# A change to a kernel

A Trainium2 kernel in Tile for eight cores. Each change is traced through the code before it is run; then its result is given, and at the end why.

## The inputs

From the reference program:

~~~python
kernel_name = 'mk_perceiver_d1_seqx_r2_4ba89f'
~~~

The reference program's inputs, by name, type and shape, before any split over the cores:

~~~text
x: bfloat16 [2, 512, 512]
ctx_1024: bfloat16 [2, 8192, 512]
L0_attn_Wq: bfloat16 [512, 512]
L0_attn_Wkv: bfloat16 [512, 128]
L0_attn_Wo: bfloat16 [512, 512]
L0_attn_norm_w: bfloat16 [512]
L0_attn_norm_b: bfloat16 [512]
L0_attn_out_norm_w: bfloat16 [512]
L0_attn_out_norm_b: bfloat16 [512]
L0_ffn_router_w: bfloat16 [8, 512]
L0_ffn_w_gate: bfloat16 [8, 1024, 512]
L0_ffn_w_up: bfloat16 [8, 1024, 512]
L0_ffn_w_down: bfloat16 [8, 512, 1024]
~~~

## The kernel

This version passes the check below.

~~~python
import concourse.bass as bass
from concourse import mybir
F32 = mybir.dt.float32
F16 = mybir.dt.float16
BF16 = mybir.dt.bfloat16
U32 = mybir.dt.uint32
ACT = mybir.ActivationFunctionType
ALU = mybir.AluOpType
AX = mybir.AxisListType
GROUPS = [list(range(8))]
EPS = 1e-5
NF = 8
def input_shard_spec():
    al = ("core_a", "core_b", "hbm")
    return {
        "ctx_1024": (None, al, None),
        "L0_ffn_w_gate": (None, al, None),
        "L0_ffn_w_up": (None, al, None),
        "L0_ffn_w_down": (None, None, al),
    }
def kernel(tc, ins, outs):
    nc = tc.nc
    x, ctx = ins["x"], ins["ctx_1024"]
    out = outs[0]
    pe, dve, act, pool = nc.tensor, nc.vector, nc.scalar, nc.gpsimd
    with (
        tc.sbuf_pool(name="cst", bufs=1) as cst,
        tc.sbuf_pool(name="wk", bufs=2) as wk,
        tc.sbuf_pool(name="sm", bufs=2) as sm,
        tc.psum_pool(name="ps", bufs=1) as ps,
    ):
        def G():
            return ps.tile([128, 512], F32, name="g", bufs=3)
        def PO():
            return ps.tile([128, 512], F32, name="po", bufs=2)
        def RT(shape=(128, 512), dt=F32):
            return ps.tile(list(shape), dt, name="r", bufs=2)
        def MT(shape=(128, 512), dt=F32):
            return ps.tile(list(shape), dt, name="m", bufs=1)
        xn = [cst.tile([128, 4, 512], BF16, name=f"xn{b}") for b in range(2)]
        cn = [[cst.tile([128, 4, 512], BF16, name=f"cn{b}{c}") for c in range(2)] for b in range(2)]
        ctxT = [[cst.tile([128, 4, 512], BF16, name=f"ctxT{c}" if b == 0 else f"ctxT1{c}") for c in range(2)] for b in range(2)]
        for k in range(4):
            nc.sync.dma_start(out=xn[0][:, k, :], in_=x[0, k * 128:(k + 1) * 128, :])
        def load_ctxT(b, c):
            nc.sync.dma_start_transpose(out=ctxT[b][c][:], in_=ctx[b, c * 512:(c + 1) * 512, :])
        def load_cn(b, c):
            nc.sync.dma_start(out=cn[b][c][:],
                              in_=ctx[b, c * 512:(c + 1) * 512, :].rearrange("(k p) d -> p k d", p=128))
        for c in range(2):
            load_ctxT(0, c)
            load_cn(0, c)
        load_ctxT(1, 0)
        load_ctxT(1, 1)
        warm = cst.tile([128, 512], BF16, name="warm")
        dve.memset(warm[:], 0.0)
        idb = cst.tile([128, 128], BF16, name="idb")
        idf = cst.tile([128, 128], F32, name="idf")
        for t in (idb, idf):
            pool.memset(t[:], 1.0)
            pool.affine_select(out=t[:], in_=t[:], compare_op=ALU.is_equal, fill=0.0, base=0,
                               pattern=[[-1, 128]], channel_multiplier=1)
        mhalf = cst.tile([128, 4], F32, name="mhalf")
        pool.memset(mhalf[:], -0.5)
        idh = cst.tile([128, 128], F16, name="idh")
        pool.tensor_copy(out=idh[:], in_=idf[:])
        onesf = cst.tile([128, 128], F32, name="onesf")
        pool.memset(onesf[:], 1.0)
        onesh = cst.tile([64, 128], F16, name="onesh")
        pool.memset(onesh[:], 1.0)
        nw = cst.tile([128, 4], F32, name="nw")
        nb = cst.tile([128, 4], F32, name="nb")
        rwT = cst.tile([128, 4, 8], F32, name="rwT")
        csr = cst.tile([128, 8], F32, name="csr")
        def warmup(n):
            t = G()
            for i in range(n):
                pe.matmul(t[:], warm[:, 0:128], warm[:], start=True, stop=True)
        def stats(src, eps1, mul, n):
            st = sm.tile([64, 6], F32, name="st" + n)
            dve.bn_stats(out=st[:], in_=src)
            mv = sm.tile([64, 2], F32, name="mv" + n)
            dve.bn_aggr(out=mv[:], in_=st[:])
            r = sm.tile([64, 1], F32, name="r" + n)
            dve.tensor_scalar(out=r[:], in0=mv[:, 1:2], scalar1=mul, scalar2=eps1, op0=ALU.mult, op1=ALU.add)
            pool.tensor_tensor(out=r[:], in0=r[:], in1=mhalf[0:64, 0:1], op=ALU.pow)
            return mv, r
        recv = [cst.tile([128, 4, 512], F32, name=f"recv{b}") for b in range(2)]
        kva = [cst.tile([68, 4, 8, 16], F16, name=f"kva{b}") for b in range(2)]
        vv = [cst.tile([128, 4, 64], F16, name=f"vv{b}") for b in range(2)]
        hsa = [cst.tile([128, 8, 4, 64], BF16, name=f"hsa{b}") for b in range(2)]
        wba = [recv[b][:].rearrange("p a f -> p (a f)").bitcast(F16)
               .rearrange("p (r e t) -> p r e t", r=8, e=8) for b in range(2)]
        yr = [[cst.tile([128, 8, 2, 64], BF16, name=f"yr{b}{i}") for i in range(2)] for b in range(2)]
        fa = [[hsa[b][64 * i:64 * i + 64].rearrange("p r k t -> p r (k t)") for i in range(2)] for b in range(2)]
        ones_col = cst.tile([128, 1], F16, name="ones_col")
        pool.memset(ones_col[:], 1.0)
        for b in range(2):
            pool.memset(kva[b][64:68], 1.0)
        shared = [t[:] for t in recv + vv + hsa + yr[0] + yr[1]] + [t[0:64] for t in kva]
        xT = [cst.tile([128, 4, 512], BF16, name="xT", bufs=2) for b in range(2)]
        rbm = [cst.tile([128, 2, 512], F32, name=f"rbm{b}") for b in range(2)]
        def prep(b):
            for k in range(4):
                tp = (G if b == 0 else PO)() if False else ps.tile([128, 4, 128], BF16, name="r" if k % 2 else "po", bufs=2)
                for j in range(4):
                    pe.transpose(tp[:, j, :], xn[b][:, k, j * 128:(j + 1) * 128], idb[:])
                if b == 0 or k % 2 == 0:
                    act.copy(out=xT[b][:, :, k * 128:(k + 1) * 128], in_=tp[:])
                else:
                    dve.tensor_copy(out=xT[b][:, :, k * 128:(k + 1) * 128], in_=tp[:])
            mv4 = cst.tile([128, 4, 2], F32, name=f"mv4{b}")
            for k in range(4):
                st = sm.tile([128, 6], F32, name=f"sta{k}", bufs=2)
                dve.bn_stats(out=st[:], in_=xn[b][:, k, :])
                dve.bn_aggr(out=mv4[:, k, :], in_=st[:])
            rm = cst.tile([128, 4, 2], F32, name=f"rm{b}")
            dve.tensor_scalar(out=rm[:, :, 0], in0=mv4[:, :, 1], scalar1=EPS, scalar2=None, op0=ALU.add)
            pool.tensor_tensor(out=rm[:, :, 0], in0=rm[:, :, 0], in1=mhalf[:], op=ALU.pow)
            dve.tensor_tensor(out=rm[:, :, 1], in0=mv4[:, :, 0], in1=rm[:, :, 0], op=ALU.mult)
            for s in range(2):
                dg = wk.tile([128, 4, 128], F32, name="dg", bufs=1)
                (dve if b == 0 else pool).tensor_tensor(
                    out=dg[:], in0=idf[:].unsqueeze(1).broadcast_to((128, 4, 128)),
                    in1=rm[:, :, s].unsqueeze(2).broadcast_to((128, 4, 128)), op=ALU.mult)
                pb = ps.tile([128, 512], F32, name="r", bufs=2)
                pe.matmul(pb[:], onesf[:], dg[:].rearrange("p a b -> p (a b)"), start=True, stop=True)
                (act.copy if s else dve.tensor_copy)(out=rbm[b][:, s, :], in_=pb[:])
        def small_transposes():
            tp = MT((128, 2, 4), BF16)
            for i, nme in enumerate(("norm_w", "norm_b")):
                pe.transpose(tp[:, i, :], rows[nme][:], idb[:4, :4])
            dve.tensor_copy(out=nw[:], in_=tp[:, 0, :])
            dve.tensor_copy(out=nb[:], in_=tp[:, 1, :])
            tp = MT((128, 4, 8), BF16)
            for k in range(4):
                pe.transpose(tp[:, k, :], rw[:, k * 128:(k + 1) * 128], idb[:8, :8])
            dve.tensor_copy(out=rwT[:], in_=tp[:])
            pc = MT((128, 8))
            for k in range(4):
                pe.matmul(pc[:], onesf[:], rwT[:, k, :], start=(k == 0), stop=(k == 3))
            dve.tensor_copy(out=csr[:], in_=pc[:])
        def weight_transposes():
            n_ = 0
            for n in ("gate", "up", "down"):
                for e in range(8):
                    tp = ps.tile([128, 4, 128], BF16, name="g", bufs=3)
                    src = wnat[n, e // 4]
                    for j in range(4):
                        pe.transpose(tp[:, j, :], src[:, e % 4, j * 128:(j + 1) * 128], idb[:])
                    if n == "down":
                        o = wdT[e // 4][:, e % 4, :].rearrange("p (j f) -> p j f", j=4)
                    else:
                        o = (wgT if n == "gate" else wuT)[:, :, e * 128:(e + 1) * 128]
                    act.copy(out=o, in_=tp[:]) if n_ % 2 else dve.tensor_copy(out=o, in_=tp[:])
                    n_ += 1
        def gemms(cc, b, sems):
            hT = cst.tile([128, NF, 512], F16, name="hT", bufs=2)
            cs = cst.tile([128, NF], F32, name=f"cs{b}")
            po = {}
            def gemm2(k, f):
                if f == 0:
                    po[k] = PO()
                pe.matmul(po[k][:], hT[:, f, k * 128:(k + 1) * 128], cn[b][f // 4][:, f % 4, :], start=(f == 0), stop=(f == NF - 1))
            def send(k):
                pt = wk.tile([128, 512], F32, name=f"pt{k}", bufs=1)
                dve.scalar_tensor_tensor(out=pt[:], in0=xn[b][:, k, :], scalar=0.125, in1=po[k][:], op0=ALU.mult, op1=ALU.add)
                inc = cc.remote_dma_broadcast_einops(
                    recv[b][:, k, :], pt[:], remote_sem=sems[k], rearrange="R (S p) f -> S (R p) f")
                cc.wait_inc(sems[k], inc, acquire=[recv[b][:, k, :]])
            LAG = 3
            for f in range(NF):
                pg = G()
                for k in range(4):
                    pe.matmul(pg[:], ctxT[b][f // 4][:, k, (f % 4) * 128:(f % 4 + 1) * 128], xT[b][:, k, :],
                              start=(k == 0), stop=(k == 3))
                scr = wk.tile([128, 512], BF16, name="scr", bufs=2)
                act.activation(out=scr[:], in_=cn[b][f // 4][:, f % 4, :], func=ACT.Copy, scale=-1.0, accum_out=cs[:, f:f + 1])
                u = wk.tile([128, 512], F32, name="u", bufs=4)
                dve.tensor_tensor(out=u[:], in0=pg[:], in1=rbm[b][:, 0, :], op=ALU.mult)
                xx = wk.tile([128, 512], F16, name="xx", bufs=4)
                dve.scalar_tensor_tensor(out=xx[:], in0=rbm[b][:, 1, :], scalar=cs[:, f:f + 1], in1=u[:], op0=ALU.mult, op1=ALU.add)
                g = wk.tile([128, 512], F16, name="g", bufs=4)
                act.activation(out=g[:], in_=xx[:], func=ACT.Gelu_apprx_tanh)
                pool.tensor_tensor(out=hT[:, f, :], in0=g[:], in1=xx[:], op=ALU.mult)
                if f >= LAG:
                    for k in range(2):
                        gemm2(k, f - LAG)
            for k in range(2):
                for f in range(NF - LAG, NF):
                    gemm2(k, f)
                send(k)
            for k in range(2, 4):
                for f in range(NF):
                    gemm2(k, f)
                send(k)
        x2 = [cst.tile([64, 512], F32, name=f"x2{b}") for b in range(2)]
        def attention(cc, b, sems):
            nmd = cst.tile([128, 4, 4], F16, name=f"nmd{b}")
            pool.memset(nmd[:], 0.0)
            x1p = MT((64, 512))
            for k in range(4):
                pe.matmul(x1p[:], sel[:, k].rearrange("p a c -> p (a c)"), recv[b][:, k, :], start=(k == 0), stop=(k == 3))
            mv, r = stats(x1p[:], EPS * EPS, 1.0 + EPS, f"b{b}")
            z0 = wk.tile([64, 512], F16, name="z0", bufs=1)
            dve.tensor_scalar(out=z0[:], in0=x1p[:], scalar1=mv[:, 0:1], scalar2=r[:], op0=ALU.subtract, op1=ALU.mult)
            x1 = wk.tile([64, 512], F32, name="x1", bufs=1)
            act.copy(out=x1[:], in_=x1p[:])
            xb = wk.tile([64, 512], F32, name="xb", bufs=1)
            pool.tensor_tensor(out=xb[:], in0=x1[:], in1=onb[:], op=ALU.add)
            zT = wk.tile([128, 4, 64], F16, name="zT", bufs=1)
            tz = RT((128, 4, 64), F16)
            for k in range(4):
                pe.transpose(tz[:, k, :], z0[:, k * 128:(k + 1) * 128], idh[0:64, 0:64])
            for k in range(4):
                if k % 2 == 0:
                    dve.tensor_scalar(out=zT[:, k, :], in0=tz[:, k, :], scalar1=nw[:, k:k + 1], scalar2=nb[:, k:k + 1],
                                      op0=ALU.mult, op1=ALU.add)
                else:
                    act.activation(out=zT[:, k, :], in_=tz[:, k, :], func=ACT.Identity, scale=nw[:, k:k + 1],
                                   bias=nb[:, k:k + 1])
            pk = MT((64, 2, 64))
            for k in range(4):
                pe.matmul(pk[:, 0, :], wkv[:, k, 0:64], zT[:, k, :], start=(k == 0), stop=(k == 3))
            for k in range(4):
                pe.matmul(pk[:, 1, :], zT[:, k, :], wkv[:, k, 64:128], start=(k == 0), stop=(k == 3))
            kk = wk.tile([64, 64], F16, name="kk", bufs=1)
            act.copy(out=kk[:], in_=pk[:, 0, :])
            vk = wk.tile([64, 64], F16, name="vk", bufs=1)
            dve.tensor_copy(out=vk[:], in_=pk[:, 1, :])
            i0 = cc.remote_dma_broadcast_einops(kva[b][0:64], kk[:].rearrange("p (j t) -> p j t", j=4), remote_sem=sems[0], repeat="R p j t -> S p j R t")
            cc.wait_inc(sems[0], i0, acquire=[kva[b][0:64]])
            i1 = cc.remote_dma_broadcast_einops(vv[b][:], vk[:].rearrange_multi_partition("(j p) f -> j p f", j=4), remote_sem=sems[1],
                                                repeat="R j p f -> S (R p) j f")
            cc.wait_inc(sems[1], i1, acquire=[vv[b][:]])
            qTa = cst.tile([68, 8, 64], F16, name=f"qTa{b}")
            pq = RT((128, 4, 64))
            for c in range(4):
                for k in range(4):
                    pe.matmul(pq[:, c, :], wq[:, k, c * 128:(c + 1) * 128], zT[:, k, :], start=(k == 0), stop=(k == 3))
            dve.tensor_scalar(out=qTa[0:64, 0::2, :], in0=pq[0:64], scalar1=0.125, scalar2=None, op0=ALU.mult)
            act.activation(out=qTa[0:64, 1::2, :], in_=pq[64:128], func=ACT.Copy, scale=0.125)
            for hp in range(4):
                s = RT()
                pe.matmul(s[:], qTa[0:64, 2 * hp:2 * hp + 2, :].rearrange("p a t -> p (a t)"),
                          kva[b][0:64].rearrange("p j r t -> p (j r t)"), start=True, stop=True)
                dve.tensor_reduce(out=nmd[:, hp, hp:hp + 1], in_=s[:], axis=AX.X, op=ALU.max, negate=True)
            nmT = MT((4, 4, 128))
            for hp in range(4):
                pe.matmul(nmT[:, hp, :], nmd[:, hp, :], idh[:], start=True, stop=True)
            act.copy(out=qTa[64:68].rearrange("p (c a) t -> p c (a t)", c=4), in_=nmT[:])
            pav = MT((128, 4, 65))
            for j in range(4):
                st = RT()
                pe.matmul(st[:], kva[b][:, j].rearrange("p r t -> p (r t)"),
                          qTa[:].rearrange("p h t -> p (h t)"), start=True, stop=True)
                p = wk.tile([128, 512], F16, name="p", bufs=4)
                act.activation(out=p[:], in_=st[:], func=ACT.Exp)
                for hp in range(4):
                    pe.matmul(pav[:, hp, 0:64], p[:, hp * 128:(hp + 1) * 128], vv[b][:, j, :],
                              start=(j == 0 and hp == 0), stop=False, skip_group_check=True)
                    pe.matmul(pav[:, hp, 64:65], p[:, hp * 128:(hp + 1) * 128], ones_col[:],
                              start=False, stop=(j == 3 and hp == 3), skip_group_check=True)
            rl = sm.tile([128, 4], F32, name="rl")
            dve.reciprocal(out=rl[:], in_=pav[:, :, 64])
            on = wk.tile([128, 4, 64], F16, name="on", bufs=1)
            dve.tensor_tensor(out=on[:], in0=pav[:, :, 0:64], in1=rl[:].unsqueeze(2).broadcast_to((128, 4, 64)), op=ALU.mult)
            to = RT((64, 4, 128), F16)
            for hp in range(4):
                pe.transpose(to[:, hp, :], on[:, hp, :], idh[:])
            oT = wk.tile([128, 4, 64], F16, name="oT", bufs=1)
            dve.tensor_copy(out=oT[0:64], in_=to[:, :, 0:64])
            act.copy(out=oT[64:128], in_=to[:, :, 64:128])
            po = RT((64, 512))
            for c in range(4):
                pe.matmul(po[:], oT[:, c, :], wo[:, c, :], start=(c == 0), stop=(c == 3))
            mv, r = stats(po[:], EPS, 1.0, f"c{b}")
            t = wk.tile([64, 512], F32, name="t", bufs=1)
            dve.scalar_tensor_tensor(out=t[:], in0=po[:], scalar=mv[:, 0:1], in1=onw[:], op0=ALU.subtract, op1=ALU.mult)
            dve.scalar_tensor_tensor(out=x2[b][:], in0=t[:], scalar=r[:], in1=xb[:], op0=ALU.mult, op1=ALU.add)
        def router(cc, b, sems):
            th = MT((128, 4, 64))
            for k in range(4):
                pe.transpose(th[:, k, :], x2[b][:, k * 128:(k + 1) * 128], idf[0:64, 0:64])
            mv, r = stats(x2[b][:], EPS, 1.0, f"d{b}")
            hs = wk.tile([64, 512], BF16, name="hs", bufs=1)
            dve.tensor_scalar(out=hs[:], in0=x2[b][:], scalar1=mv[:, 0:1], scalar2=r[:], op0=ALU.subtract, op1=ALU.mult)
            x2T = wk.tile([128, 4, 64], F32, name="x2T", bufs=1)
            act.copy(out=x2T[:], in_=th[:])
            tb = RT((128, 4, 64), BF16)
            for k in range(4):
                pe.transpose(tb[:, k, :], hs[:, k * 128:(k + 1) * 128], idb[0:64, 0:64])
            hsb = wk.tile([128, 4, 64], BF16, name="hsb", bufs=1)
            act.copy(out=hsb[:], in_=tb[:])
            i0 = cc.remote_dma_broadcast_einops(hsa[b][:], hsb[:], remote_sem=sems[0], repeat="R p k t -> S p R k t")
            cc.wait_inc(sems[0], i0, acquire=[hsa[b][:]])
            pl = MT((64, 8))
            for k in range(4):
                pe.matmul(pl[:], x2T[:, k, :], rwT[:, k, :], start=(k == 0), stop=(k == 3))
            lg = sm.tile([64, 8], F32, name="lg")
            dve.scalar_tensor_tensor(out=lg[:], in0=csr[0:64], scalar=mv[:, 0:1], in1=pl[:], op0=ALU.mult, op1=ALU.subtract)
            dve.tensor_scalar(out=lg[:], in0=lg[:], scalar1=r[:], scalar2=-1.0, op0=ALU.mult, op1=ALU.mult)
            top = sm.tile([64, 8], F32, name="top")
            dve.max(out=top[:], in_=lg[:])
            ix = sm.tile([64, 8], U32, name="ix")
            dve.max_index(out=ix[:], in_max=top[:], in_values=lg[:])
            ixf = sm.tile([64, 2], F32, name="ixf")
            dve.tensor_copy(out=ixf[:], in_=ix[:, 0:2])
            S28 = (64, 2, 8)
            lg2 = lg[:].unsqueeze(1).broadcast_to(S28)
            tm2 = top[:, 0:2].unsqueeze(2).broadcast_to(S28)
            oh = sm.tile([64, 2, 8], F32, name="oh")
            dve.tensor_tensor(out=oh[:], in0=iota8[0:64].unsqueeze(1).broadcast_to(S28),
                              in1=ixf[:].unsqueeze(2).broadcast_to(S28), op=ALU.is_equal)
            d = sm.tile([64, 2, 8], F32, name="d")
            dve.tensor_tensor(out=d[:], in0=lg2, in1=tm2, op=ALU.subtract)
            e = sm.tile([64, 2, 8], F32, name="e")
            dve.tensor_scalar(out=e[:], in0=d[:], scalar1=0.0, scalar2=None, op0=ALU.min)
            act.activation(out=e[:], in_=e[:], func=ACT.Exp)
            fa_ = sm.tile([64, 2, 8], F32, name="fa_")
            dve.scalar_tensor_tensor(out=fa_[:], in0=lg2, scalar=-1.0, in1=tm2, op0=ALU.mult, op1=ALU.max)
            kp = sm.tile([64, 2, 8], F32, name="kp")
            dve.scalar_tensor_tensor(out=kp[:], in0=fa_[:], scalar=-0.02, in1=d[:], op0=ALU.mult, op1=ALU.is_le)
            dve.scalar_tensor_tensor(out=kp[:, 1], in0=oh[:, 0], scalar=1.0, in1=kp[:, 1], op0=ALU.is_lt, op1=ALU.mult)
            dve.tensor_tensor(out=e[:], in0=e[:], in1=kp[:], op=ALU.mult)
            sg = sm.tile([64, 2], F32, name="sg")
            dve.tensor_reduce(out=sg[:], in_=e[:], axis=AX.X, op=ALU.add)
            dve.tensor_scalar(out=sg[:], in0=sg[:], scalar1=2.0, scalar2=None, op0=ALU.mult)
            dve.reciprocal(out=sg[:], in_=sg[:])
            W = sm.tile([64, 8], F32, name="W")
            dve.tensor_scalar(out=W[:], in0=oh[:, 0], scalar1=sg[:, 0:1], scalar2=None, op0=ALU.mult)
            dve.scalar_tensor_tensor(out=W[:], in0=oh[:, 1], scalar=sg[:, 1:2], in1=W[:], op0=ALU.mult, op1=ALU.add)
            dw = wk.tile([64, 8, 64], F16, name="dw", bufs=1)
            dve.tensor_tensor(out=dw[:], in0=idh[0:64, 0:64].unsqueeze(1).broadcast_to((64, 8, 64)),
                              in1=W[:].unsqueeze(2).broadcast_to((64, 8, 64)), op=ALU.mult)
            pw = RT()
            pe.matmul(pw[:], onesh[:], dw[:].rearrange("p e t -> p (e t)"), start=True, stop=True)
            wb = wk.tile([128, 8, 64], F16, name="wb", bufs=1)
            act.copy(out=wb[:].rearrange("p e t -> p (e t)"), in_=pw[:])
            i1 = cc.remote_dma_broadcast_einops(wba[b], wb[:], remote_sem=sems[1], repeat="R p e t -> S p R e t")
            cc.wait_inc(sems[1], i1, acquire=[wba[b]])
        def moe(cc, b, sems):
            ha = cst.tile([128, 8, 512], BF16, name="hT", bufs=2)
            for e in range(8):
                pg, pu = G(), PO()
                for w_, p_ in ((wgT, pg), (wuT, pu)):
                    for k in range(4):
                        pe.matmul(p_[:].rearrange("p (r t) -> p r t", r=8), w_[:, k, e * 128:(e + 1) * 128],
                                  hsa[b][:, :, k, :], start=(k == 0), stop=(k == 3))
                th = wk.tile([128, 512], F32, name="th", bufs=2)
                act.activation(out=th[:], in_=pg[:], func=ACT.Tanh, scale=0.5)
                a = wk.tile([128, 512], F32, name="u", bufs=4)
                dve.scalar_tensor_tensor(out=a[:], in0=th[:], scalar=1.0, in1=pg[:], op0=ALU.add, op1=ALU.mult)
                m = wk.tile([128, 512], F32, name="m", bufs=2)
                dve.tensor_tensor(out=m[:], in0=a[:], in1=pu[:], op=ALU.mult)
                pool.tensor_tensor(out=ha[:, e, :].rearrange("p (r t) -> p r t", r=8), in0=m[:].rearrange("p (r t) -> p r t", r=8),
                                   in1=wba[b][:, :, e, :], op=ALU.mult)
            for i in range(2):
                ys = wk.tile([128, 8, 2, 64], BF16, name=f"ys{i}", bufs=1)
                for jj in range(2):
                    j = 2 * i + jj
                    py = (PO if j % 2 == 0 else G)()
                    for e in range(8):
                        pe.matmul(py[:], wdT[e // 4][:, e % 4, j * 128:(j + 1) * 128], ha[:, e, :], start=(e == 0), stop=(e == 7))
                    act.copy(out=ys[:, :, jj, :], in_=py[:].rearrange("p (r t) -> p r t", r=8))
                inc = cc.remote_dma_broadcast_einops(yr[b][i][:], ys[:], remote_sem=sems[i], rearrange="R p S j t -> S p R j t")
                cc.wait_inc(sems[i], inc, acquire=[yr[b][i][:]])
        ov = out.rearrange("b (k r i) d -> b k i r d", k=4, r=8)
        def home(cc, b, sems):
            for i in range(2):
                pz = RT((64, 256))
                for jj in range(2):
                    for R in range(8):
                        pe.matmul(pz[:, jj * 128:(jj + 1) * 128], yr[b][i][:, R, jj, :], idb[:], start=(R == 0), stop=(R == 7),
                                  skip_group_check=True)
                fo = wk.tile([64, 256], BF16, name=f"fo{i}", bufs=1)
                c_ = slice(i * 256, (i + 1) * 256)
                dve.tensor_tensor(out=fo[:], in0=pz[:], in1=x2[b][:, c_], op=ALU.add)
                inc = cc.remote_dma_broadcast_einops(fa[b][i], fo[:], remote_sem=sems[i], repeat="R p f -> S p R f")
                cc.wait_inc(sems[i], inc, acquire=[fa[b][i]])
                for k in range(4):
                    (nc.sync if k % 2 == 0 else nc.scalar).dma_start(out=ov[b, k][:, :, c_], in_=fa[b][i][k * 16:(k + 1) * 16])
        with tc.collective(replica_groups=GROUPS, shared_outs=shared, sems=24) as cc:
            S = list(cc.sems)
            for k in range(4):
                nc.sync.dma_start(out=xn[1][:, k, :], in_=x[1, k * 128:(k + 1) * 128, :])
            load_cn(1, 0)
            load_cn(1, 1)
            rows = {}
            for i, n in enumerate(["norm_w", "norm_b"]):
                t = cst.tile([4, 128], BF16, name=n + "r")
                nc.sync.dma_start(out=t[:], in_=ins["L0_attn_" + n].rearrange("(k p) -> k p", p=128))
                rows[n] = t
            rw = cst.tile([8, 512], BF16, name="rw")
            nc.sync.dma_start(out=rw[:], in_=ins["L0_ffn_router_w"][:, :])
            wkv = cst.tile([128, 4, 128], BF16, name="wkv")
            nc.sync.dma_start(out=wkv[:], in_=ins["L0_attn_Wkv"].rearrange("(k p) d -> p k d", p=128))
            wq = cst.tile([128, 4, 512], BF16, name="wq")
            nc.sync.dma_start(out=wq[:], in_=ins["L0_attn_Wq"].rearrange("(k p) d -> p k d", p=128))
            onw = cst.tile([64, 512], BF16, name="onw")
            nc.sync.dma_start(out=onw[:], in_=ins["L0_attn_out_norm_w"].rearrange("(o d) -> o d", o=1).broadcast_to((64, 512)))
            onb = cst.tile([64, 512], BF16, name="onb")
            nc.sync.dma_start(out=onb[:], in_=ins["L0_attn_out_norm_b"].rearrange("(o d) -> o d", o=1).broadcast_to((64, 512)))
            wo = cst.tile([128, 4, 512], BF16, name="wo")
            nc.sync.dma_start(out=wo[:], in_=ins["L0_attn_Wo"].rearrange("(k p) d -> p k d", p=128))
            warmup(5)
            prep(0)
            sel = cst.tile([128, 4, 4, 16], F32, name="sel")
            pool.memset(sel[:], 0.0)
            selm = cst.tile([128, 16], F32, name="selm")
            dve.tensor_reduce(out=selm[:], in_=idf[:].rearrange("p (r i) -> p i r", r=8), axis=AX.X, op=ALU.add)
            for k in range(4):
                pool.tensor_copy(out=sel[:, k, k, :], in_=selm[:])
            iota8 = cst.tile([128, 8], F32, name="iota8")
            pool.iota(iota8[:], pattern=[[1, 8]], base=0, channel_multiplier=0, allow_small_or_imprecise_dtypes=True)
            gemms(cc, 0, S[0:4])
            prep(1)
            small_transposes()
            attention(cc, 0, S[4:6])
            wnat = {}
            for n, tags in (("gate", ("ctxT0", "ctxT1")), ("up", ("cn00", "cn01")), ("down", ("xn0", "rbm0"))):
                for c in range(2):
                    t = cst.tile([128, 4, 512], BF16, name=tags[c])
                    for e in range(4):
                        w_ = ins["L0_ffn_w_" + n][c * 4 + e]
                        if n == "down":
                            nc.sync.dma_start(out=t[:, e, :].rearrange("p (j f) -> p j f", j=4),
                                              in_=w_.rearrange("(j p) f -> p j f", p=128))
                        else:
                            nc.sync.dma_start(out=t[:, e, :], in_=w_)
                    wnat[n, c] = t
            gemms(cc, 1, S[6:10])
            wdT = [cst.tile([128, 4, 512], BF16, name="xT", bufs=2) for i in range(2)]
            wgT = cst.tile([128, 4, 1024], BF16, name="wgT")
            wuT = cst.tile([128, 4, 1024], BF16, name="wuT")
            weight_transposes()
            with tc.high_priority():
                router(cc, 0, S[10:12])
            attention(cc, 1, S[12:14])
            router(cc, 1, S[14:16])
            moe(cc, 0, S[16:18])
            home(cc, 0, S[18:20])
            moe(cc, 1, S[20:22])
            home(cc, 1, S[22:24])
~~~

## The check

Each version is built for the chip and then run in the instruction-level simulator with its race detector on. The run must end, and the outputs must be finite and agree with the reference within bounds. A version can fail by a data race, a semaphore race, a deadlock, NaN or inf, wrong values, a read of memory that it has not written, or a refusal by the build. The simulator fills memory that was never written with NaN and refuses most reads of bytes that still belong to an earlier tile. Tile gives a tile its slot at its first write; tiles of one tag take their slots in the order in which the code first writes them, while other ready work may be reordered; a deadlock over slots is found when the kernel is built.

## Change 1, to the kernel above

~~~diff
--- before.py
+++ after.py
@@ -60,13 +60,11 @@
             pool.memset(t[:], 1.0)
             pool.affine_select(out=t[:], in_=t[:], compare_op=ALU.is_equal, fill=0.0, base=0,
                                pattern=[[-1, 128]], channel_multiplier=1)
-        mhalf = cst.tile([128, 4], F32, name="mhalf")
-        pool.memset(mhalf[:], -0.5)
         idh = cst.tile([128, 128], F16, name="idh")
         pool.tensor_copy(out=idh[:], in_=idf[:])
         onesf = cst.tile([128, 128], F32, name="onesf")
         pool.memset(onesf[:], 1.0)
-        onesh = cst.tile([64, 128], F16, name="onesh")
+        onesh = cst.tile([128, 128], F16, name="onesh")
         pool.memset(onesh[:], 1.0)
         nw = cst.tile([128, 4], F32, name="nw")
         nb = cst.tile([128, 4], F32, name="nb")
@@ -82,8 +80,10 @@
             mv = sm.tile([64, 2], F32, name="mv" + n)
             dve.bn_aggr(out=mv[:], in_=st[:])
             r = sm.tile([64, 1], F32, name="r" + n)
-            dve.tensor_scalar(out=r[:], in0=mv[:, 1:2], scalar1=mul, scalar2=eps1, op0=ALU.mult, op1=ALU.add)
-            pool.tensor_tensor(out=r[:], in0=r[:], in1=mhalf[0:64, 0:1], op=ALU.pow)
+            if mul != 1.0:
+                dve.tensor_scalar(out=r[:], in0=mv[:, 1:2], scalar1=mul, scalar2=None, op0=ALU.mult)
+            pool.tensor_scalar(out=r[:], in0=r[:] if mul != 1.0 else mv[:, 1:2], scalar1=eps1, scalar2=-0.5,
+                              op0=ALU.add, op1=ALU.pow)
             return mv, r
         recv = [cst.tile([128, 4, 512], F32, name=f"recv{b}") for b in range(2)]
         kva = [cst.tile([68, 4, 8, 16], F16, name=f"kva{b}") for b in range(2)]
@@ -100,32 +100,50 @@
         shared = [t[:] for t in recv + vv + hsa + yr[0] + yr[1]] + [t[0:64] for t in kva]
         xT = [cst.tile([128, 4, 512], BF16, name="xT", bufs=2) for b in range(2)]
         rbm = [cst.tile([128, 2, 512], F32, name=f"rbm{b}") for b in range(2)]
-        def prep(b):
-            for k in range(4):
-                tp = (G if b == 0 else PO)() if False else ps.tile([128, 4, 128], BF16, name="r" if k % 2 else "po", bufs=2)
-                for j in range(4):
-                    pe.transpose(tp[:, j, :], xn[b][:, k, j * 128:(j + 1) * 128], idb[:])
-                if b == 0 or k % 2 == 0:
-                    act.copy(out=xT[b][:, :, k * 128:(k + 1) * 128], in_=tp[:])
-                else:
-                    dve.tensor_copy(out=xT[b][:, :, k * 128:(k + 1) * 128], in_=tp[:])
+        def prep_x(b, k):
+            tp = ps.tile([128, 4, 128], BF16, name="r" if k % 2 or b else "po", bufs=2)
+            for j in range(4):
+                pe.transpose(tp[:, j, :], xn[b][:, k, j * 128:(j + 1) * 128], idb[:])
+            act.copy(out=xT[b][:, :, k * 128:(k + 1) * 128], in_=tp[:])
+        def prep_stats(b, rm):
             mv4 = cst.tile([128, 4, 2], F32, name=f"mv4{b}")
             for k in range(4):
                 st = sm.tile([128, 6], F32, name=f"sta{k}", bufs=2)
                 dve.bn_stats(out=st[:], in_=xn[b][:, k, :])
                 dve.bn_aggr(out=mv4[:, k, :], in_=st[:])
-            rm = cst.tile([128, 4, 2], F32, name=f"rm{b}")
-            dve.tensor_scalar(out=rm[:, :, 0], in0=mv4[:, :, 1], scalar1=EPS, scalar2=None, op0=ALU.add)
-            pool.tensor_tensor(out=rm[:, :, 0], in0=rm[:, :, 0], in1=mhalf[:], op=ALU.pow)
-            dve.tensor_tensor(out=rm[:, :, 1], in0=mv4[:, :, 0], in1=rm[:, :, 0], op=ALU.mult)
+            rf = cst.tile([128, 2, 4], F32, name=f"rf{b}")
+            pool.tensor_scalar(out=rf[:, 0, :], in0=mv4[:, :, 1], scalar1=EPS, scalar2=-0.5, op0=ALU.add, op1=ALU.pow)
+            dve.tensor_tensor(out=rf[:, 1, :], in0=mv4[:, :, 0], in1=rf[:, 0, :], op=ALU.mult)
+            dve.tensor_copy(out=rm[:, 0], in_=rf[:])
+            dve.tensor_tensor(out=rm[:, 1], in0=rf[:], in1=rm[:, 0], op=ALU.subtract)
+        def prep_diag(b, rm, s):
+            dg = []
+            for i in range(2):
+                t = wk.tile([128, 4, 128], F16, name="dg", bufs=4)
+                dve.tensor_tensor(out=t[:], in0=idh[:].unsqueeze(1).broadcast_to((128, 4, 128)),
+                                  in1=rm[:, i, s, :].unsqueeze(2).broadcast_to((128, 4, 128)), op=ALU.mult)
+                dg.append(t)
+            return dg
+        def prep_bc(b, s, dg):
+            pb = ps.tile([128, 512], F32, name="r", bufs=2)
+            for i in range(2):
+                pe.matmul(pb[:], onesh[:], dg[i][:].rearrange("p a b -> p (a b)"), start=(i == 0), stop=(i == 1))
+            (act.copy if s else dve.tensor_copy)(out=rbm[b][:, s, :], in_=pb[:])
+        def rm_tile(b):
+            return cst.tile([128, 2, 2, 4], F16, name=f"rm{b}")
+        def prep1():
+            rm = rm_tile(1)
+            prep_x(1, 0)
+            prep_x(1, 1)
+            yield 1
+            prep_x(1, 2)
+            prep_x(1, 3)
+            prep_stats(1, rm)
+            dg = [prep_diag(1, rm, s) for s in range(2)]
+            yield 8
             for s in range(2):
-                dg = wk.tile([128, 4, 128], F32, name="dg", bufs=1)
-                (dve if b == 0 else pool).tensor_tensor(
-                    out=dg[:], in0=idf[:].unsqueeze(1).broadcast_to((128, 4, 128)),
-                    in1=rm[:, :, s].unsqueeze(2).broadcast_to((128, 4, 128)), op=ALU.mult)
-                pb = ps.tile([128, 512], F32, name="r", bufs=2)
-                pe.matmul(pb[:], onesf[:], dg[:].rearrange("p a b -> p (a b)"), start=True, stop=True)
-                (act.copy if s else dve.tensor_copy)(out=rbm[b][:, s, :], in_=pb[:])
+                prep_bc(1, s, dg[s])
+            yield 0
         def small_transposes():
             tp = MT((128, 2, 4), BF16)
             for i, nme in enumerate(("norm_w", "norm_b")):
@@ -154,10 +172,12 @@
                         o = (wgT if n == "gate" else wuT)[:, :, e * 128:(e + 1) * 128]
                     act.copy(out=o, in_=tp[:]) if n_ % 2 else dve.tensor_copy(out=o, in_=tp[:])
                     n_ += 1
+                    yield
         def gemms(cc, b, sems):
             hT = cst.tile([128, NF, 512], F16, name="hT", bufs=2)
             cs = cst.tile([128, NF], F32, name=f"cs{b}")
             po = {}
+            later = []
             def gemm2(k, f):
                 if f == 0:
                     po[k] = PO()
@@ -174,33 +194,46 @@
                 for k in range(4):
                     pe.matmul(pg[:], ctxT[b][f // 4][:, k, (f % 4) * 128:(f % 4 + 1) * 128], xT[b][:, k, :],
                               start=(k == 0), stop=(k == 3))
-                scr = wk.tile([128, 512], BF16, name="scr", bufs=2)
+                    if k == 1:
+                        yield
+                scr = wk.tile([128, 512], BF16, name="scr", bufs=1)
                 act.activation(out=scr[:], in_=cn[b][f // 4][:, f % 4, :], func=ACT.Copy, scale=-1.0, accum_out=cs[:, f:f + 1])
+                if b == 0 and f == 1:
+                    for s in range(2):
+                        prep_bc(0, s, dg0[s])
                 u = wk.tile([128, 512], F32, name="u", bufs=4)
-                dve.tensor_tensor(out=u[:], in0=pg[:], in1=rbm[b][:, 0, :], op=ALU.mult)
                 xx = wk.tile([128, 512], F16, name="xx", bufs=4)
-                dve.scalar_tensor_tensor(out=xx[:], in0=rbm[b][:, 1, :], scalar=cs[:, f:f + 1], in1=u[:], op0=ALU.mult, op1=ALU.add)
                 g = wk.tile([128, 512], F16, name="g", bufs=4)
-                act.activation(out=g[:], in_=xx[:], func=ACT.Gelu_apprx_tanh)
-                pool.tensor_tensor(out=hT[:, f, :], in0=g[:], in1=xx[:], op=ALU.mult)
+                later.append((f, pg, u, xx, g))
+                if b == 1 or f >= 1:
+                    for (f_, pg_, u_, xx_, g_) in later:
+                        dve.tensor_tensor(out=u_[:], in0=pg_[:], in1=rbm[b][:, 0, :], op=ALU.mult)
+                        dve.scalar_tensor_tensor(out=xx_[:], in0=rbm[b][:, 1, :], scalar=cs[:, f_:f_ + 1], in1=u_[:],
+                                                 op0=ALU.mult, op1=ALU.add)
+                        act.activation(out=g_[:], in_=xx_[:], func=ACT.Gelu_apprx_tanh)
+                        pool.tensor_tensor(out=hT[:, f_, :], in0=g_[:], in1=xx_[:], op=ALU.mult)
+                    later.clear()
+                yield
                 if f >= LAG:
                     for k in range(2):
                         gemm2(k, f - LAG)
-            for k in range(2):
-                for f in range(NF - LAG, NF):
-                    gemm2(k, f)
-                send(k)
-            for k in range(2, 4):
-                for f in range(NF):
-                    gemm2(k, f)
-                send(k)
+                    yield
+            rest = [(k, f) for k in range(2) for f in range(NF - LAG, NF)] + [(k, f) for k in range(2, 4) for f in range(NF)]
+            for i, (k, f) in enumerate(rest):
+                gemm2(k, f)
+                if f == NF - 1:
+                    send(k)
+                if i % 2 == 1:
+                    yield
         x2 = [cst.tile([64, 512], F32, name=f"x2{b}") for b in range(2)]
         def attention(cc, b, sems):
             nmd = cst.tile([128, 4, 4], F16, name=f"nmd{b}")
             pool.memset(nmd[:], 0.0)
-            x1p = MT((64, 512))
+            x1p = MT((64, 512)) if b == 0 else ps.tile([64, 512], F32, name="po", bufs=2)
             for k in range(4):
                 pe.matmul(x1p[:], sel[:, k].rearrange("p a c -> p (a c)"), recv[b][:, k, :], start=(k == 0), stop=(k == 3))
+                if k >= 1 and k < 3:
+                    yield SUMGAP[b][k - 1]
             mv, r = stats(x1p[:], EPS * EPS, 1.0 + EPS, f"b{b}")
             z0 = wk.tile([64, 512], F16, name="z0", bufs=1)
             dve.tensor_scalar(out=z0[:], in0=x1p[:], scalar1=mv[:, 0:1], scalar2=r[:], op0=ALU.subtract, op1=ALU.mult)
@@ -209,6 +242,7 @@
             xb = wk.tile([64, 512], F32, name="xb", bufs=1)
             pool.tensor_tensor(out=xb[:], in0=x1[:], in1=onb[:], op=ALU.add)
             zT = wk.tile([128, 4, 64], F16, name="zT", bufs=1)
+            yield 4
             tz = RT((128, 4, 64), F16)
             for k in range(4):
                 pe.transpose(tz[:, k, :], z0[:, k * 128:(k + 1) * 128], idh[0:64, 0:64])
@@ -219,6 +253,7 @@
                 else:
                     act.activation(out=zT[:, k, :], in_=tz[:, k, :], func=ACT.Identity, scale=nw[:, k:k + 1],
                                    bias=nb[:, k:k + 1])
+            yield 2
             pk = MT((64, 2, 64))
             for k in range(4):
                 pe.matmul(pk[:, 0, :], wkv[:, k, 0:64], zT[:, k, :], start=(k == 0), stop=(k == 3))
@@ -240,37 +275,58 @@
                     pe.matmul(pq[:, c, :], wq[:, k, c * 128:(c + 1) * 128], zT[:, k, :], start=(k == 0), stop=(k == 3))
             dve.tensor_scalar(out=qTa[0:64, 0::2, :], in0=pq[0:64], scalar1=0.125, scalar2=None, op0=ALU.mult)
             act.activation(out=qTa[0:64, 1::2, :], in_=pq[64:128], func=ACT.Copy, scale=0.125)
+            yield 5
             for hp in range(4):
+                if hp == 2:
+                    yield 2
                 s = RT()
                 pe.matmul(s[:], qTa[0:64, 2 * hp:2 * hp + 2, :].rearrange("p a t -> p (a t)"),
                           kva[b][0:64].rearrange("p j r t -> p (j r t)"), start=True, stop=True)
                 dve.tensor_reduce(out=nmd[:, hp, hp:hp + 1], in_=s[:], axis=AX.X, op=ALU.max, negate=True)
+            yield 3
             nmT = MT((4, 4, 128))
             for hp in range(4):
                 pe.matmul(nmT[:, hp, :], nmd[:, hp, :], idh[:], start=True, stop=True)
             act.copy(out=qTa[64:68].rearrange("p (c a) t -> p c (a t)", c=4), in_=nmT[:])
+            yield 2
             pav = MT((128, 4, 65))
-            for j in range(4):
+            pj = []
+            def scores(j):
                 st = RT()
                 pe.matmul(st[:], kva[b][:, j].rearrange("p r t -> p (r t)"),
                           qTa[:].rearrange("p h t -> p (h t)"), start=True, stop=True)
                 p = wk.tile([128, 512], F16, name="p", bufs=4)
                 act.activation(out=p[:], in_=st[:], func=ACT.Exp)
+                pj.append(p)
+            def av(j):
                 for hp in range(4):
-                    pe.matmul(pav[:, hp, 0:64], p[:, hp * 128:(hp + 1) * 128], vv[b][:, j, :],
+                    pe.matmul(pav[:, hp, 0:64], pj[j][:, hp * 128:(hp + 1) * 128], vv[b][:, j, :],
                               start=(j == 0 and hp == 0), stop=False, skip_group_check=True)
-                    pe.matmul(pav[:, hp, 64:65], p[:, hp * 128:(hp + 1) * 128], ones_col[:],
+                    pe.matmul(pav[:, hp, 64:65], pj[j][:, hp * 128:(hp + 1) * 128], ones_col[:],
                               start=False, stop=(j == 3 and hp == 3), skip_group_check=True)
+            scores(0)
+            scores(1)
+            yield 2
+            scores(2)
+            scores(3)
+            av(0)
+            yield 2
+            av(1)
+            av(2)
+            yield 1
+            av(3)
             rl = sm.tile([128, 4], F32, name="rl")
             dve.reciprocal(out=rl[:], in_=pav[:, :, 64])
             on = wk.tile([128, 4, 64], F16, name="on", bufs=1)
             dve.tensor_tensor(out=on[:], in0=pav[:, :, 0:64], in1=rl[:].unsqueeze(2).broadcast_to((128, 4, 64)), op=ALU.mult)
+            yield 2
             to = RT((64, 4, 128), F16)
             for hp in range(4):
                 pe.transpose(to[:, hp, :], on[:, hp, :], idh[:])
             oT = wk.tile([128, 4, 64], F16, name="oT", bufs=1)
             dve.tensor_copy(out=oT[0:64], in_=to[:, :, 0:64])
             act.copy(out=oT[64:128], in_=to[:, :, 64:128])
+            yield 2
             po = RT((64, 512))
             for c in range(4):
                 pe.matmul(po[:], oT[:, c, :], wo[:, c, :], start=(c == 0), stop=(c == 3))
@@ -278,6 +334,7 @@
             t = wk.tile([64, 512], F32, name="t", bufs=1)
             dve.scalar_tensor_tensor(out=t[:], in0=po[:], scalar=mv[:, 0:1], in1=onw[:], op0=ALU.subtract, op1=ALU.mult)
             dve.scalar_tensor_tensor(out=x2[b][:], in0=t[:], scalar=r[:], in1=xb[:], op0=ALU.mult, op1=ALU.add)
+            yield 4
         def router(cc, b, sems):
             th = MT((128, 4, 64))
             for k in range(4):
@@ -287,6 +344,7 @@
             dve.tensor_scalar(out=hs[:], in0=x2[b][:], scalar1=mv[:, 0:1], scalar2=r[:], op0=ALU.subtract, op1=ALU.mult)
             x2T = wk.tile([128, 4, 64], F32, name="x2T", bufs=1)
             act.copy(out=x2T[:], in_=th[:])
+            yield 3
             tb = RT((128, 4, 64), BF16)
             for k in range(4):
                 pe.transpose(tb[:, k, :], hs[:, k * 128:(k + 1) * 128], idb[0:64, 0:64])
@@ -333,12 +391,14 @@
             dw = wk.tile([64, 8, 64], F16, name="dw", bufs=1)
             dve.tensor_tensor(out=dw[:], in0=idh[0:64, 0:64].unsqueeze(1).broadcast_to((64, 8, 64)),
                               in1=W[:].unsqueeze(2).broadcast_to((64, 8, 64)), op=ALU.mult)
+            yield 5
             pw = RT()
-            pe.matmul(pw[:], onesh[:], dw[:].rearrange("p e t -> p (e t)"), start=True, stop=True)
+            pe.matmul(pw[:], onesh[0:64, :], dw[:].rearrange("p e t -> p (e t)"), start=True, stop=True)
             wb = wk.tile([128, 8, 64], F16, name="wb", bufs=1)
             act.copy(out=wb[:].rearrange("p e t -> p (e t)"), in_=pw[:])
             i1 = cc.remote_dma_broadcast_einops(wba[b], wb[:], remote_sem=sems[1], repeat="R p e t -> S p R e t")
             cc.wait_inc(sems[1], i1, acquire=[wba[b]])
+            yield 0
         def moe(cc, b, sems):
             ha = cst.tile([128, 8, 512], BF16, name="hT", bufs=2)
             for e in range(8):
@@ -347,6 +407,8 @@
                     for k in range(4):
                         pe.matmul(p_[:].rearrange("p (r t) -> p r t", r=8), w_[:, k, e * 128:(e + 1) * 128],
                                   hsa[b][:, :, k, :], start=(k == 0), stop=(k == 3))
+                        if k % 2:
+                            yield
                 th = wk.tile([128, 512], F32, name="th", bufs=2)
                 act.activation(out=th[:], in_=pg[:], func=ACT.Tanh, scale=0.5)
                 a = wk.tile([128, 512], F32, name="u", bufs=4)
@@ -357,17 +419,26 @@
                                    in1=wba[b][:, :, e, :], op=ALU.mult)
             for i in range(2):
                 ys = wk.tile([128, 8, 2, 64], BF16, name=f"ys{i}", bufs=1)
-                for jj in range(2):
+                py = [PO(), G()]
+                def down(jj, e):
                     j = 2 * i + jj
-                    py = (PO if j % 2 == 0 else G)()
-                    for e in range(8):
-                        pe.matmul(py[:], wdT[e // 4][:, e % 4, j * 128:(j + 1) * 128], ha[:, e, :], start=(e == 0), stop=(e == 7))
-                    act.copy(out=ys[:, :, jj, :], in_=py[:].rearrange("p (r t) -> p r t", r=8))
-                inc = cc.remote_dma_broadcast_einops(yr[b][i][:], ys[:], remote_sem=sems[i], rearrange="R p S j t -> S p R j t")
-                cc.wait_inc(sems[i], inc, acquire=[yr[b][i][:]])
+                    pe.matmul(py[jj][:], wdT[e // 4][:, e % 4, j * 128:(j + 1) * 128], ha[:, e, :], start=(e == 0), stop=(e == 7))
+                order = [(0, e) for e in range(8)] + [(1, e) for e in range(8)]
+                if i == 0:
+                    order = [(0, e) for e in range(7)] + [(1, e) for e in range(7)] + [(0, 7), (1, 7)]
+                for n_, (jj, e) in enumerate(order):
+                    down(jj, e)
+                    if e == 7:
+                        act.copy(out=ys[:, :, jj, :], in_=py[jj][:].rearrange("p (r t) -> p r t", r=8))
+                    if n_ == 15:
+                        inc = cc.remote_dma_broadcast_einops(yr[b][i][:], ys[:], remote_sem=sems[i], rearrange="R p S j t -> S p R j t")
+                        cc.wait_inc(sems[i], inc, acquire=[yr[b][i][:]])
+                    if n_ % 2:
+                        yield
         ov = out.rearrange("b (k r i) d -> b k i r d", k=4, r=8)
         def home(cc, b, sems):
             for i in range(2):
+                yield 8 if i == 0 else 6
                 pz = RT((64, 256))
                 for jj in range(2):
                     for R in range(8):
@@ -379,7 +450,7 @@
                 inc = cc.remote_dma_broadcast_einops(fa[b][i], fo[:], remote_sem=sems[i], repeat="R p f -> S p R f")
                 cc.wait_inc(sems[i], inc, acquire=[fa[b][i]])
                 for k in range(4):
-                    (nc.sync if k % 2 == 0 else nc.scalar).dma_start(out=ov[b, k][:, :, c_], in_=fa[b][i][k * 16:(k + 1) * 16])
+                    (nc.sync if k % 2 == 0 or b == 0 else nc.scalar).dma_start(out=ov[b, k][:, :, c_], in_=fa[b][i][k * 16:(k + 1) * 16])
         with tc.collective(replica_groups=GROUPS, shared_outs=shared, sems=24) as cc:
             S = list(cc.sems)
             for k in range(4):
@@ -403,8 +474,6 @@
             nc.sync.dma_start(out=onb[:], in_=ins["L0_attn_out_norm_b"].rearrange("(o d) -> o d", o=1).broadcast_to((64, 512)))
             wo = cst.tile([128, 4, 512], BF16, name="wo")
             nc.sync.dma_start(out=wo[:], in_=ins["L0_attn_Wo"].rearrange("(k p) d -> p k d", p=128))
-            warmup(5)
-            prep(0)
             sel = cst.tile([128, 4, 4, 16], F32, name="sel")
             pool.memset(sel[:], 0.0)
             selm = cst.tile([128, 16], F32, name="selm")
@@ -413,32 +482,48 @@
                 pool.tensor_copy(out=sel[:, k, k, :], in_=selm[:])
             iota8 = cst.tile([128, 8], F32, name="iota8")
             pool.iota(iota8[:], pattern=[[1, 8]], base=0, channel_multiplier=0, allow_small_or_imprecise_dtypes=True)
-            gemms(cc, 0, S[0:4])
-            prep(1)
-            small_transposes()
-            attention(cc, 0, S[4:6])
-            wnat = {}
-            for n, tags in (("gate", ("ctxT0", "ctxT1")), ("up", ("cn00", "cn01")), ("down", ("xn0", "rbm0"))):
-                for c in range(2):
-                    t = cst.tile([128, 4, 512], BF16, name=tags[c])
-                    for e in range(4):
-                        w_ = ins["L0_ffn_w_" + n][c * 4 + e]
-                        if n == "down":
-                            nc.sync.dma_start(out=t[:, e, :].rearrange("p (j f) -> p j f", j=4),
-                                              in_=w_.rearrange("(j p) f -> p j f", p=128))
-                        else:
-                            nc.sync.dma_start(out=t[:, e, :], in_=w_)
-                    wnat[n, c] = t
-            gemms(cc, 1, S[6:10])
-            wdT = [cst.tile([128, 4, 512], BF16, name="xT", bufs=2) for i in range(2)]
-            wgT = cst.tile([128, 4, 1024], BF16, name="wgT")
-            wuT = cst.tile([128, 4, 1024], BF16, name="wuT")
-            weight_transposes()
-            with tc.high_priority():
-                router(cc, 0, S[10:12])
-            attention(cc, 1, S[12:14])
-            router(cc, 1, S[14:16])
-            moe(cc, 0, S[16:18])
-            home(cc, 0, S[18:20])
-            moe(cc, 1, S[20:22])
-            home(cc, 1, S[22:24])
+            def run(main, side=None, cnt=0, flush=False):
+                for _ in main:
+                    cnt -= 1
+                    while side is not None and cnt <= 0:
+                        cnt = next(side, 1 << 30)
+                if flush:
+                    for _ in side:
+                        pass
+                return cnt
+            def both(*gens):
+                for g in gens:
+                    yield from g
+            SUMGAP = [[2, 3], [1, 1]]
+            with tc.manual_schedule():
+                warmup(5)
+                rm0 = rm_tile(0)
+                for k in range(4):
+                    prep_x(0, k)
+                prep_stats(0, rm0)
+                dg0 = [prep_diag(0, rm0, s) for s in range(2)]
+                run(gemms(cc, 0, S[0:4]), prep1(), 20)
+                small_transposes()
+                wnat = {}
+                for n, tags in (("gate", ("ctxT0", "ctxT1")), ("up", ("cn00", "cn01")), ("down", ("xn0", "rbm0"))):
+                    for c in range(2):
+                        t = cst.tile([128, 4, 512], BF16, name=tags[c])
+                        for e in range(4):
+                            w_ = ins["L0_ffn_w_" + n][c * 4 + e]
+                            if n == "down":
+                                nc.sync.dma_start(out=t[:, e, :].rearrange("p (j f) -> p j f", j=4),
+                                                  in_=w_.rearrange("(j p) f -> p j f", p=128))
+                            else:
+                                nc.sync.dma_start(out=t[:, e, :], in_=w_)
+                        wnat[n, c] = t
+                a0 = both(attention(cc, 0, S[4:6]), router(cc, 0, S[10:12]))
+                left = run(gemms(cc, 1, S[6:10]), a0, 3)
+                wdT = [cst.tile([128, 4, 512], BF16, name="xT", bufs=2) for i in range(2)]
+                wgT = cst.tile([128, 4, 1024], BF16, name="wgT")
+                wuT = cst.tile([128, 4, 1024], BF16, name="wuT")
+                run(weight_transposes(), a0, left, flush=True)
+                a1 = both(attention(cc, 1, S[12:14]), router(cc, 1, S[14:16]))
+                run(moe(cc, 0, S[16:18]), a1, 0, flush=True)
+                h0 = home(cc, 0, S[18:20])
+                run(moe(cc, 1, S[20:22]), h0, 0, flush=True)
+                run(home(cc, 1, S[22:24]))
~~~

### Trace

1. The diff in order.
- `mhalf` goes; `onesh` grows from 64 to 128 partitions.
- `stats`: the pow moves into one `pool.tensor_scalar`.
- `prep` is split into `prep_x`, `prep_stats`, `prep_diag`, `prep_bc`, `prep1`; `rm` becomes F16 [128,2,2,4], `rf` is new, `dg` is F16 with `bufs=4`.
- `weight_transposes`, `gemms`, `attention`, `router`, `moe`, `home` become generators; `scr` drops to one slot; `gemms(0)` delays its f=0 epilogue.
- `x1p` for b=1 takes tag `po`; the score and value matmuls are regrouped.
- `moe` down-projection takes `py = [PO(), G()]` in a new order.
- `home(0)` stores go only through sync.
- The tail interleaves generators under `tc.manual_schedule()`; weight loads come before attention 0.

2. Removed name: does any `mhalf` reader remain? Its two uses, in `stats` and `prep`, are both replaced. With `mul == 1.0`, Pool reads `mv[:, 1:2]` and writes all of `r`; with `1.0 + EPS`, DVE writes `r` first and Pool updates it. Both operands are in SBUF, which Pool may access. The value is (var*mul+eps1)^-0.5, as before.

3. Broadcast arithmetic. `rf[:,0]` is rstd and `rf[:,1]` mean*rstd, both written before `rm[:, 0]` copies them to F16. `rm[:, 1]` holds the remainder. `rm[:, i, s, :]` indexes half, then statistic, matching [128,2,2,4]. The matmul pair `start=(i == 0), stop=(i == 1)` adds both halves in one fp32 bank. For values near 1 the remainder is about 5e-4 and its F16 spacing is tiny, so precision holds. `onesh` has 128 memset rows; the router now slices `onesh[0:64, :]`, matching `dw`'s 64 partitions.

4. `dg` slots: `dg0` takes four. They are read at f=1 by `prep_bc(0, s, dg0[s])`. `prep1` starts at main yield 20; f=0 to 2 give two yields each and later f three, so yield 20 is at f=7. The four slots have had their readers by then.

5. Does `prep1` finish, given no flush in `run(gemms(cc, 0, S[0:4]), prep1(), 20)`? Yields: 8*2 + 5 = 21, plus 22 entries of `rest` giving 11, total 32. Side steps fall at yield 20, then 21, then 29, where `prep_bc(1, ...)` runs and the yield of 0 makes the while loop exhaust the generator. So `xT[1]` and `rbm[1]` are written before `gemms(1)`.

6. `gemms` PSUM. For b=0, f=0 appends to `later`; f=1 broadcasts, then processes both entries. Two `g` tiles of three are live. `gemm2(k, 0)` first runs at f=3, after hT[:,0] is produced. At the end `rest` runs (0,5),(0,6),(0,7), sends k=0, does the same for k=1, then k=2 takes the slot of k=0 after its send. Never more than two `po` tiles are live. All eight f values occur once per k.

7. Attention 0 beside `gemms(1)` uses only `m` and `r`. `x1p` is read by stats, `z0` and `x1` before `pk` is written; `nmT` is copied before `pav`; `pav` is consumed before router's `th`. Nothing in `gemms` or `weight_transposes` writes `m`. Each `st` of tag `r` has its Exp queued before another is needed. The four `p` tiles exactly fill `bufs=4`, and `av(0)` follows `scores(3)`, so no fifth is needed.

8. Attention 1 beside `moe(0)`: can three `po` tiles be live? At the first moe yield only `pg` k=0,1 is written; `x1p` k=0,1 are written. Next yield: `x1p` k=2. Then `pu` k=0,1 takes the second slot, and the side writes k=3 and queues all readers of `x1p`. `pu` for e=1 takes its slot only after those. Two are live at most, so no slot cycle.

9. `moe` down step, i=0: the order has 7+7+2 = 16 entries; copies fall at n_=14 and 15, and the send follows at n_=15. For i=1, copies fall at 7 and 15. The `jj` groups occupy different banks, so their interleaved `start` flags do not clear each other. The Trainium skill's PSUM page limits that clearing to one bank and the written quadrants.

10. Earlier weight loads reuse `ctxT0`, `ctxT1`, `cn00`, `cn01`, `xn0`, `rbm0`. Readers are `gemms(0)` and its preparation, all written by the end of the first `run`. `wdT` takes `xT` slots only after `gemms(1)`. `ha` likewise follows the `hT` readers.

11. Cross-core aliasing. `wba[b]` overlays `recv[b]`: could a peer's weights land before the sum reads? A sender reaches router only after `kva` from all cores, and each core sends `kk` only after its complete `x1p`. `fa` overlays `hsa`: `home` needs `yr` from every core, sent after `ha` for all e, hence after every `hsa[b]` read. Each of the 24 semaphores still serves one send and its wait. The flushes finish router(0) before `moe(0)` and router(1) before `moe(1)`; the wait chain is the same on every core, each send preceding its wait.

12. Space is tight, so bytes per partition, 32-byte padded. `cst`: xn, cn, ctxT 40960; warm and constants 2816; nw, nb, rwT, csr 224; recv 16384; kva, vv 3072; hsa, yr 16384; ones_col 32; xT, rbm 16384; mv4, rf, rm 192; hT 16384; cs 64; x2 4096; nmd, qTa 2112; rows, rw 1536; wkv, wq, onw, onb, wo 11264; sel, selm, iota8 1120; wgT, wuT 16384. Sum 149408. `wk`: dg 4096, pt 8192, scr 1024, u 8192, xx and g 8192, p 4096, th and m 8192, ys 4096, fo 1024, attention's other tiles 8960, router's 4608. Sum 60672. `sm`: 2496. Total 212576 against about 212,800 (the SBUF page's 224 minus 16 KiB, about 208 KiB). It fits by about 200 bytes; `scr` with one slot helps to pay for `dg`.

13. Weighing: no slot cycle, uninitialised read or unordered reuse was found. The riskiest access is `x1p` in `po` beside moe, closed by step 8's two-live count; residual doubt lies in the margin of about 200 bytes and the unprinted `manual_schedule`. The forecast is a pass.

Verdict before the run: it passes the check (chance of passing: 80 in 100).

### Result

The version was refused by the build.

~~~text
AssertionError: tensor_scalar on nc.gpsimd: op0=add and op1=pow must each be one of bypass, add, subtract, mult, max, min, is_equal, is_gt, is_ge, is_le, is_lt, the Pool engine's TENSOR_SCALAR op set (neuron-cc: NCC_IXCG966 "Instruction engine check failed (Pool)"; a bit-vector op pair is a Vector-engine-only form there, NCC_IBIR766). not_equal and the bit-vector ops run on nc.vector.tensor_scalar; divide, pow, mod and abs_max on neither engine's tensor_scalar
~~~

## Trying a fix

The message refuses a `tensor_scalar` on `nc.gpsimd` whose `op0=add` and `op1=pow` are not both in Pool's set for that instruction: `add` is in it, `pow` is not, and the Vector engine's `tensor_scalar` does not take `pow` either. Change 1 wrote that pair twice, in `stats` and in `prep_stats`. `prep_stats(0, rm0)` is built first, so its call is the likely one refused; `stats` has the same slip. Step 2 checked operands and value but not the instruction's operations. The passing version raised to the power with `pool.tensor_tensor` and an exponent tile. One repair is to supply that form in both places and bring back its exponent operand `mhalf`. Moving `pow` to DVE's `tensor_scalar` would be refused too. The split broadcast, the generators and the manual order can stay.

~~~diff
--- before.py
+++ after.py
@@ -61,4 +61,6 @@
             pool.affine_select(out=t[:], in_=t[:], compare_op=ALU.is_equal, fill=0.0, base=0,
                                pattern=[[-1, 128]], channel_multiplier=1)
+        mhalf = cst.tile([128, 4], F32, name="mhalf")
+        pool.memset(mhalf[:], -0.5)
         idh = cst.tile([128, 128], F16, name="idh")
         pool.tensor_copy(out=idh[:], in_=idf[:])
@@ -81,8 +83,6 @@
             dve.bn_aggr(out=mv[:], in_=st[:])
             r = sm.tile([64, 1], F32, name="r" + n)
-            if mul != 1.0:
-                dve.tensor_scalar(out=r[:], in0=mv[:, 1:2], scalar1=mul, scalar2=None, op0=ALU.mult)
-            pool.tensor_scalar(out=r[:], in0=r[:] if mul != 1.0 else mv[:, 1:2], scalar1=eps1, scalar2=-0.5,
-                              op0=ALU.add, op1=ALU.pow)
+            dve.tensor_scalar(out=r[:], in0=mv[:, 1:2], scalar1=mul, scalar2=eps1, op0=ALU.mult, op1=ALU.add)
+            pool.tensor_tensor(out=r[:], in0=r[:], in1=mhalf[0:64, 0:1], op=ALU.pow)
             return mv, r
         recv = [cst.tile([128, 4, 512], F32, name=f"recv{b}") for b in range(2)]
@@ -113,5 +113,6 @@
                 dve.bn_aggr(out=mv4[:, k, :], in_=st[:])
             rf = cst.tile([128, 2, 4], F32, name=f"rf{b}")
-            pool.tensor_scalar(out=rf[:, 0, :], in0=mv4[:, :, 1], scalar1=EPS, scalar2=-0.5, op0=ALU.add, op1=ALU.pow)
+            dve.tensor_scalar(out=rf[:, 0, :], in0=mv4[:, :, 1], scalar1=EPS, scalar2=None, op0=ALU.add)
+            pool.tensor_tensor(out=rf[:, 0, :], in0=rf[:, 0, :], in1=mhalf[:], op=ALU.pow)
             dve.tensor_tensor(out=rf[:, 1, :], in0=mv4[:, :, 0], in1=rf[:, 0, :], op=ALU.mult)
             dve.tensor_copy(out=rm[:, 0], in_=rf[:])
~~~

No `tensor_scalar` with `pow` remains; both replacements use instruction forms of the passing version, and the value is unchanged. `mhalf` costs 32 bytes per partition, so step 12's total becomes 212608 against about 212,800, leaving about 200. Its shape [128, 4] matches `rf[:, 0, :]`. The build stopped early, so a slot or order fault under `manual_schedule`, above all around `x1p` in `po`, could still have been hidden. None was found on recounting, and a pass is likely. Chance of passing: 77 in 100.

The patched version passed the check.

The patched version passed the check in the simulator; it was not run on a chip. The patch cures the fault for the check: both forms that the rule refuses are gone and the same value is computed. The two sites were mended together, so neither hunk was tested alone. It gives up the merged Pool instruction: the add is back on DVE, and `mhalf` takes its 32 bytes again. The split broadcast and the manual order stay.

## Why change 1 failed

The deciding rule is the builder's, stated in the message: on `nc.gpsimd`, both operations of a `tensor_scalar` must come from that instruction's own set, and the power is outside it. Before the change the two sites were protected by their form: DVE's `tensor_scalar` did only multiply and add, and the power went through `pool.tensor_tensor` against `mhalf`, a different instruction that the passing kernel builds with.

On a chip. The build refuses this version, so no program exists and nothing reaches a chip.

The trace in hindsight. Step 2 closed the new Pool instruction with "Both operands are in SBUF, which Pool may access" and then checked only the formula. Memory reach was tested; whether Pool's `tensor_scalar` accepts `op1=ALU.pow` was assumed. Step 3 took `rf[:,0]` as rstd with no look at the same form in `prep_stats`.

The printed code gave a hint: both old sites split the work, the add in `dve.tensor_scalar` and the power in `pool.tensor_tensor` with a tile of -0.5. The diff removes that split and brings in a pairing of instruction and operation found nowhere in the passing kernel. The code does not list the permitted operations, so the builder's rule had to be known.

Step 12's conclusion that the space suffices holds: the patched version built with `mhalf` back, 32 bytes within the margin that the step counted as left. Step 13 named that margin and `manual_schedule` as the doubts, not the new operation.

To carry over. When a change puts an ALU op into another instruction or on another engine, check that op against the set allowed for that exact instruction on that engine; `pow` in `tensor_tensor` says nothing about `pow` in `tensor_scalar`.
